# A change to a kernel

A Trainium2 kernel in raw Bass. Each change is traced through the code before it is run; then its result is given, and at the end why.

## The inputs

The reference program's inputs, by name, type and shape:

~~~text
L0_attn_hidden_states: float32 [8, 256, 128]
L0_attn_Wq: float32 [256, 128]
L0_attn_Wk: float32 [256, 128]
L0_attn_Wv: float32 [1024, 128]
L0_attn_Wo: float32 [128, 1024]
L0_ffn_mix_kernel: float32 [3, 128]
L0_ffn_W1: float32 [9, 128, 32]
L0_ffn_b1: float32 [9, 32]
L0_ffn_W2: float32 [9, 32, 128]
L0_ffn_b2: float32 [9, 128]
L0_ffn_Wo1: float32 [128, 32]
L0_ffn_bo1: float32 [32]
L0_ffn_Wo2: float32 [32, 9]
L0_ffn_bo2: float32 [9]
L0_ffn_gamma: float32 [128]
L0_ffn_beta: float32 [128]
~~~

## The kernel

This version passes the check below. Parts that the changes do not touch are left out, as marked.

~~~python
from contextlib import ExitStack
import concourse.bass as bass
from concourse import mybir
F32 = mybir.dt.float32
BF16 = mybir.dt.bfloat16
ALU = mybir.AluOpType
ACT = mybir.ActivationFunctionType
AX = mybir.AxisListType
P = 128
NSEQ, L, D = 8, 256, 128
NT = L // P
HEADS, FEAT, HD = 16, 16, 64
GROUP = 4
NG = HEADS // GROUP
HALF = HD // 2
PATHS, DM = 9, 32
HID = PATHS * DM
SLAB = 4
KCH = (PATHS + HID) // 3
QSLOT = (0, 0, 0, 1, 1, 2)
KSLOT = (0, 1, 2, 0, 1, 0)
NSLOT = len(QSLOT)
# ... lines 23 to 57 stand in the diff
    if not attends(t):
        dropped += ["v1", "v3"]
    if not prepares(t):
        dropped += ["axt", "q", "k", "v0", "v2"]
    return [n for n in FULL if n not in dropped]
def on_bank(names, b):
    return sum(BANK[n] == b for n in names)
def fills_before_step(b, t):
    n = 0
    for u in range(FIRST_LOOP if not isinstance(t, int) else t):
        n += on_bank(order(u), b)
    return n if isinstance(t, int) else (t - FIRST_LOOP) * on_bank(FULL, b) + n
def fills_before(name, t):
    b = BANK[name]
    return b, fills_before_step(b, t) + on_bank(order(t)[:order(t).index(name)], b)
def fills_through_last_out(t):
    b = BANK["ot"]
    return b, fills_before_step(b, t) - (0 if isinstance(t, int) and t > NSEQ else 1)
def macaron(nc, x_d, wq_d, wk_d, wv_d, wo_d, mix_d, w1_d, b1_d, w2_d, b2_d, wo1_d, bo1_d, wo2_d, bo2_d,
            gamma_d, beta_d, out_d):
    with ExitStack() as ctx:
# ... lines 79 to 91 left out
        wq_in = sb("wq_in", [P, NT, D])
        wk_in = sb("wk_in", [P, NT, D])
        wv_in = sb("wv_in", [P, 8, D])
# ... lines 95 to 99 left out
        w1 = sb("w1", [P, PATHS, DM])
        wo1 = sb("wo1", [P, DM])
        wo2_rows = sb("wo2_rows", [P, PATHS])
        wo2_diag = sb("wo2_diag", [P, SLAB, PATHS])
        w2 = sb("w2", [P, 3, D])
        w2_paths = sb("w2_paths", [3 * DM, 3, D])
        b1_rows = sb("b1_rows", [3 * DM, 3])
        b1_diag = sb("b1_diag", [3 * DM, 3, PATHS])
        b2 = sb("b2", [PATHS, D])
        bo1 = sb("bo1", [P, 1])
        bo2 = sb("bo2", [P, SLAB, PATHS])
        mix = sb("mix", [P, 3])
        gamma = sb("gamma", [P, D])
        beta = sb("beta", [P, D])
# ... lines 114 to 117 left out
        moments = sb("moments", [P, SLAB, 2])
        rstd = sb("rstd", [P, SLAB])
# ... lines 120 to 122 left out
        th = sb("th", [P, P])
# ... lines 124 to 136 left out
        a_moments = sb("a_moments", [P, NT, 2])
        a_rstd = sb("a_rstd", [P, NT])
# ... lines 139 to 159 left out
        mix_loaded = sem("mix_loaded")
        ffn_loaded = sem("ffn_loaded")
        gate_loaded = sem("gate_loaded")
        w2_loaded = sem("w2_loaded")
        bias_loaded = sem("bias_loaded")
        scale_loaded = sem("scale_loaded")
        qkv_loaded = sem("qkv_loaded")
# ... lines 167 to 173 left out
        in_moments = sem("in_moments")
        in_rstd = sem("in_rstd")
# ... lines 176 to 183 left out
        xb_ready = sem("xb_ready")
        x_new_ready = sem("x_new_ready")
        a_moments_ready = sem("a_moments_ready")
        a_rstd_ready = sem("a_rstd_ready")
# ... lines 188 to 204 left out
        stored = sem("stored")
# ... lines 206 to 212 left out
        def await_filled(eng, name, t=0):
            b, n = fills_before(name, t)
            eng.wait_ge(filled[b], n + 1)
            return G[b], emptied[b]
        def wait_apart(eng, *waits):
            values = [v if isinstance(v, int) else eng.to_reg(v) for _, v in waits]
            eng.wait_ge(x_loaded, 16)
            for (signal, _), v in zip(waits, values):
                eng.wait_ge(signal, v)
# ... lines 222 to 232 left out
                self.mark(ins)
                self.wait()
        block = ctx.enter_context(nc.Block())
        @block.sync
        def _(sp):
# ... lines 238 to 253 stand in the diff
            def load_next_x(t, seq):
                wait_apart(sp, (xn_ready, t + 1), (xb_ready, t + 1))
                load_x(seq)
            def store_out(t):
                wait_apart(sp, (x_new_ready, 2 * t + 2))
                sp.dma_start(out_d[t - 3].rearrange("(n p) d -> p n d", p=P),
                             x_new[:, NT:SLAB, :]).then_inc(stored, 16)
            def restack(t):
                if not (isinstance(t, int) and t == 0):
                    wait_apart(sp, (s_filled[0], 4 * t), (s_filled[1], 4 * t))
                for part in range(3):
                    for i, (stack, slots) in enumerate(((qs, QSLOT), (ks, KSLOT))):
                        sp.wait_ge(part_ready[part], 2 * t + i + 1)
                        for j in range(NSLOT):
                            if slots[j] == part:
                                sp.dma_start(stack[FEAT * j:FEAT * (j + 1), :].rearrange("f (r x) -> f r x", r=8),
# ... lines 270 to 276 left out
            with sp.Fori(3, NSEQ - 1) as t:
                load_next_x(t, t + 1)
                store_out(t)
                wait_apart(sp, (stored, 16 * (t - 2)))
                restack(t)
            load_next_x(NSEQ - 1, NSEQ - 1)
# ... lines 283 to 291 stand in the diff
        @block.gpsimd
        def _(pool):
            link = Chain(pool, pool_step)
            def select(v, compare, fill, base, pattern, channel, signal=None):
# ... lines 296 to 298 left out
                if signal is None:
                    link.mark(ins)
                else:
                    ins.then_inc(signal, 1)
# ... lines 303 to 305 left out
            def inverse_std(moments_t, rstd_t, ready, signal, t, j):
                wait_apart(pool, (ready, t + 1))
                link.then(pool.tensor_scalar(rstd_t[:, j], moments_t[:, j, 1], EPS_LN, 1.0, ALU.add, ALU.mult))
                pool.tensor_tensor(rstd_t[:, j], rstd_t[:, j], minus_half[:, j], ALU.pow).then_inc(signal, 1)
            def constants():
# ... lines 311 to 313 left out
                for p in range(PATHS):
                    pool.memset(descending[:, :, p:p + 1], float(PATHS - p))
                pool.memset(X[:, NT:SLAB, :], 0.0).then_inc(zeros_ready, 1)
                link.mark(pool.memset(wo2_diag[:, :, :], 1.0))
                select(wo2_diag[:, :, :], ALU.is_ge, 0.0, 0, [[-DM, SLAB], [0, PATHS]], 1)
# ... lines 319 to 323 left out
                pool.wait_ge(gate_loaded, 16 * 3)
                pool.tensor_tensor(wo2_diag[:, :, :], wo2_diag[:, :, :],
                                   wo2_rows[:, :].unsqueeze(1).to_broadcast([P, SLAB, PATHS]), ALU.mult)
                pool.wait_ge(bias_loaded, 16 * 3)
# ... lines 328 to 330 left out
                pool.wait_ge(scale_loaded, 16 * 2)
# ... lines 332 to 345 left out
            def residual(t):
                j = tiles(t)
                if isinstance(t, int) and t == 0:
                    pool.wait_ge(halves_ready, 1)
                else:
                    pool.wait_ge(x_new_ready, 2 * t)
                pool.wait_ge(xn_ready, t + 1)
                pool.tensor_tensor(xb[:, j, :], X[:, j, :],
                                   beta_half[:, :].unsqueeze(1).to_broadcast([P, j.stop - j.start, D]),
                                   ALU.add).then_inc(xb_ready, 1)
            def off_diagonal(t, g):
                n = (t - 1) * NG + g + 2
                wait_apart(pool, (squared[0], n), (squared[1], n))
                a = A[g % 2][:, 2, :, :]
                pool.tensor_scalar(a, a, 1.0, 1.0, ALU.add, ALU.mult).then_inc(off_ready, 1)
            def keep_residuals(t):
                if ends(t):
                    if not (isinstance(t, int) and t == 2):
                        b, n = fills_through_last_out(t)
                        wait_apart(pool, (emptied[b], n))
                    link.then(pool.tensor_scalar(x_res[:, :, :], x_kept[:, :, :], 1.0, 1.0, ALU.mult, ALU.mult))
                    pool.sem_inc(x_res_ready, 1)
                if attends(t):
                    wait_apart(pool, (x_new_ready, 2 * t - 1))
                    pool.tensor_scalar(x_kept[:, :, :], x_new[:, 0:NT, :], 1.0, 1.0, ALU.mult, ALU.mult)\
                        .then_inc(kept_ready, 1)
            def second_parts(t):
                for i in range(2):
                    b, n = fills_before("qk"[i], t)
                    waits = [(emptied[b], n + 1)]
                    if not (isinstance(t, int) and t == 0):
                        waits.append((stack_loaded, STACK_COUNT * t))
                    wait_apart(pool, *waits)
# ... lines 379 to 397 stand in the diff
                    off_diagonal(t, 0)
# ... lines 399 to 411 stand in the diff
            attention_constants()
            step(1)
            first = link.n
            with pool.Fori(FIRST_LOOP, NSEQ) as t:
                link.base, link.n = (t - FIRST_LOOP) * POOL_STEPS + first, 0
                step(t)
                assert link.n == POOL_STEPS
            link.base, link.n = first + POOL_STEPS * (NSEQ - FIRST_LOOP), 0
            for t in range(NSEQ, LAST + 1):
                step(t)
# ... lines 422 to 441 stand in the diff
                    src = g_[:, :]
                    if name in ("wq", "wk"):
                        dst, src = {"wq": wqT, "wk": wkT}[name][:, :, :, :], by_feature(g_)
                    elif name in ("wv0", "wv1"):
                        i = int(name[2])
                        dst = wvT[:, 512 * i:512 * i + 512]
                    else:
                        i = int(name[2])
                        dst, src = woT[:, 4 * i:4 * i + 4, :], src.rearrange("p (a b) -> p a b", b=P)
                    copy(dst, src).then_inc(done, 1)
            for signal in (squared[0], squared[1], num_ready, den_ready):
                act.sem_inc(signal, 1)
            def transposed_slab(t):
                g_, done = await_filled(act, "fxt", t)
# ... lines 456 to 459 left out
                s = slice(tiles(t).start // NT, tiles(t).stop // NT)
                copy(xT[:, s, 1:L + 1], g_[:, :].rearrange("p (s t) -> p s t", s=NT)[:, s, :]).then_inc(done, 1)
            def tanh(t):
                g_, done = await_filled(act, "th", t)
                if isinstance(t, int) and t == 0:
                    act.wait_ge(gate_loaded, 16 * 3)
                rows = slice(DM * tiles(t).start, DM * tiles(t).stop)
                act.activation(th[rows, :], g_[rows, 0:P], ACT.Tanh, bias=bo1[rows, 0:1]).then_inc(done, 1)
            def hidden_transposed(t, j):
                g_, done = await_filled(act, f"ht{j}", t)
                copy(hT[0:KCH, j, :], g_[0:KCH, 0:3 * P]).then_inc(done, 1)
            def square(t, g):
                n = (t - 1) * NG + g
                a = A[g % 2]
                for p, (dst, src) in enumerate(((a[:, 0, :, :], S[:, 0, :].rearrange("p (h q) -> p h q", h=GROUP)),
# ... lines 475 to 479 left out
                    act.activation(dst, src, ACT.Square, bias=1.0, scale=0.25).then_inc(squared[p], 1)
            def take_num(seq, g):
                act.wait_ge(av_done, seq * NG + g + 1)
                copy(num[:, g, :, :], N[:, :].rearrange("p (e q) -> p e q", e=2)).then_inc(num_ready, 1)
            def take_den(seq):
                act.wait_ge(av_done, (seq + 1) * NG)
                act.activation(den[:, :], Dn[:, 0:L], ACT.Identity, bias=eps[:, 0:1]).then_inc(den_ready, 1)
            def take_out(t):
                g_, done = await_filled(act, "o", t)
                copy(oT[:, :], g_[:, 0:L]).then_inc(done, 1)
# ... lines 490 to 493 left out
                        act.wait_ge(stack_loaded, STACK_COUNT * t)
                    copy(parts[:, i, 0, :], g_[:, :]).then_inc(part_ready[0], 1)
            def take_value(t, i):
                g_, done = await_filled(act, f"v{i}", t)
# ... lines 498 to 531 stand in the diff
                if prepares(t):
                    g_, done = await_filled(act, "axt", t)
                    copy(xaT[:, :], g_[:, 0:L]).then_inc(done, 1)
                if attends(t):
                    square(t, 3)
                if prepares(t):
                    first_parts(t)
                if attends(t):
                    take_num(t - 1, 2)
# ... lines 541 to 546 stand in the diff
                step(t)
            for t in range(NSEQ, LAST + 1):
                step(t)
        @block.vector
        def _(dve):
            link = Chain(dve, dve_step)
            def statistics(src, st, mo, tiles, signal):
                for i in tiles:
                    ins = dve.bn_stats(st[:, i, :], src[:, i, :])
                link.mark(ins)
                wait_apart(dve, (link.sem, link.base + link.n))
                for i in tiles:
                    ins = dve.bn_aggr(mo[:, i, :], st[:, i, :])
                ins.then_inc(signal, 1)
            def normalise(dst, src, mo, rs, tiles):
                for i in tiles:
                    ins = dve.tensor_scalar(dst[:, i, :], src[:, i, :], mo[:, i, 0:1], rs[:, i:i + 1],
# ... lines 564 to 573 stand in the diff
                statistics(X, stats, moments, tile_range(t), in_moments)
            def norm_in(t):
                dve.wait_ge(in_rstd, t + 1)
                normalise(xn, X, moments, rstd, tile_range(t)).then_inc(xn_ready, 1)
            def mix_tokens(t):
                b, n = fills_before("fxt", t)
                dve.wait_ge(emptied[b], n + 1)
                if isinstance(t, int) and t == 0:
                    dve.wait_ge(mix_loaded, 16)
                s = slice(tiles(t).start // NT, tiles(t).stop // NT)
                link.then(dve.tensor_scalar(xm[:, s, :], xT[:, s, 0:L], mix[:, 0:1], None, ALU.mult))
                link.then(dve.scalar_tensor_tensor(xm[:, s, :], xT[:, s, 1:L + 1], mix[:, 1:2], xm[:, s, :],
                                                   ALU.mult, ALU.add))
                dve.scalar_tensor_tensor(xm[:, s, :], xT[:, s, 2:L + 2], mix[:, 2:3], xm[:, s, :],
                                         ALU.mult, ALU.add).then_inc(xm_ready, 1)
            def choose_path(t):
                g_, done = await_filled(dve, "sc", t)
                j = tiles(t)
                n = j.stop - j.start
                if isinstance(t, int) and t == 0:
                    dve.wait_ge(gate_loaded, 16 * 3)
                dve.tensor_tensor(score[:, j, :], g_[:, 0:n * PATHS].rearrange("p (a b) -> p a b", b=PATHS),
                                  bo2[:, j, :], ALU.add).then_inc(done, 1)
                dve.wait_ge(done, fills_before("sc", t)[1] + 1)
                link.then(dve.tensor_reduce(best[:, j], score[:, j, :], AX.X, ALU.max))
                wide = best[:, j].unsqueeze(2).to_broadcast([P, n, PATHS])
                link.then(dve.tensor_tensor(hit[:, j, :], score[:, j, :], wide, ALU.is_ge))
                link.then(dve.tensor_tensor(hit[:, j, :], hit[:, j, :], descending[:, j, :], ALU.mult))
                link.then(dve.tensor_reduce(best[:, j], hit[:, j, :], AX.X, ALU.max))
                link.then(dve.tensor_tensor(hm[:, j, 0:PATHS], hit[:, j, :], wide, ALU.is_equal))
            def bias_rows():
                g_, done = await_filled(dve, "bias")
                dve.tensor_tensor(w2[0:PATHS, 0, :], g_[0:PATHS, 0:D], b2[:, :], ALU.add).then_inc(done, 1)
            def mask_hidden(t, j):
                g_, done = await_filled(dve, f"h{j}", t)
                dve.tensor_tensor(hm[:, j, PATHS:].rearrange("p (a b) -> p a b", b=DM),
                                  g_[:, 0:HID].rearrange("p (a b) -> p a b", b=DM),
                                  hm[:, j, 0:PATHS].unsqueeze(2).to_broadcast([P, PATHS, DM]),
                                  ALU.mult).then_inc(done, 1)
            def add_paths(t):
                g_, done = await_filled(dve, "w2", t)
                j = tiles(t)
                dve.tensor_tensor(z[:, j, :], g_[:, :].rearrange("p (a b) -> p a b", b=D)[:, j, :], xn[:, j, :],
                                  ALU.add).then_inc(done, 1)
                dve.wait_ge(done, fills_before("w2", t)[1] + 1)
                statistics(z, z_stats, z_moments, tile_range(t), z_moments_ready)
            def norm_out(t):
                dve.wait_ge(z_rstd_ready, t + 1)
                link.mark(normalise(zn, z, z_moments, z_rstd, tile_range(t)))
            def scale_out(t, half):
                if NT * half not in tile_range(t):
                    dve.wait_ge(x_new_ready, 2 * t + half)
                    dve.sem_inc(x_new_ready, 1)
                    return
                j = slice(NT * half, NT * (half + 1))
                if j.start == tiles(t).start:
                    link.wait()
                if isinstance(t, int) and t == 0:
                    dve.wait_ge(halves_ready, 1)
                link.then(dve.tensor_tensor(zn[:, j, :], zn[:, j, :],
                                            gamma_half[:, :].unsqueeze(1).to_broadcast([P, NT, D]), ALU.mult))
                if j.start == tiles(t).start:
                    dve.wait_ge(xb_ready, t + 1)
# ... lines 637 to 643 stand in the diff
                statistics(x_new, a_stats, a_moments, range(NT), a_moments_ready)
            def norm_seq(t):
                dve.wait_ge(a_rstd_ready, t + 1)
                normalise(xa, x_new, a_moments, a_rstd, range(NT)).then_inc(xa_ready, 1)
# ... lines 648 to 658 left out
            def mask_diagonal(t, g):
                n = (t - 1) * NG + g + 2
                if isinstance(n, int) and n == 2:
                    dve.wait_ge(const_ready, 1)
                dve.wait_ge(squared[0], n)
                dve.wait_ge(squared[1], n)
                a = A[g % 2][:, 0:2, :, :].rearrange("p b h q -> p (b h) q")
                dve.scalar_tensor_tensor(a, a, 1.0, causal[:, :].unsqueeze(1).to_broadcast([P, 2 * GROUP, P]),
                                         ALU.add, ALU.mult).then_inc(diag_ready, 1)
            def invert_den(seq):
                dve.wait_ge(den_ready, seq + 2)
                dve.reciprocal(rden[:, :], den[:, :]).then_inc(rden_ready, 1)
            def divide(t, i):
                g_, done = await_filled(dve, f"b{i}", t)
                dve.wait_ge(num_ready, (t - 2) * NG + 2 * i + 3)
                wide = g_[:, :].rearrange("p (g q) -> p g q", g=2).unsqueeze(2).to_broadcast([P, 2, 2, L])
                dve.tensor_tensor(yT[:, 2 * i:2 * i + 2, :, :], num[:, 2 * i:2 * i + 2, :, :], wide,
                                  ALU.mult).then_inc(done, 1)
# ... lines 677 to 700 stand in the diff
                if attends(t):
                    mask_diagonal(t, 0)
                add_paths(t)
                if attends(t):
                    mask_diagonal(t, 1)
                norm_out(t)
                scale_out(t, 0)
                if prepares(t):
                    norm_seq_statistics(t)
                scale_out(t, 1)
                if prepares(t):
# ... lines 712 to 718 stand in the diff
                    split_rest(t)
                if attends(t):
                    mask_diagonal(t, 3)
# ... lines 722 to 758 stand in the diff
            step(1)
            first = link.n
            with dve.Fori(FIRST_LOOP, NSEQ) as t:
                link.base, link.n = (t - FIRST_LOOP) * DVE_STEPS + first, 0
                step(t)
                assert link.n == DVE_STEPS, link.n
            link.base, link.n = first + DVE_STEPS * (NSEQ - FIRST_LOOP), 0
            for t in range(NSEQ, LAST + 1):
                step(t)
        @block.tensor
        def _(pe):
            pe.wait_ge(ident_ready, 1)
            def transpose_weights(*names):
                for name in names:
# ... lines 773 to 776 left out
                    else:
                        pe.wait_ge(qkv_loaded, 16 * 3)
                        sources = {"wq": [wq_in[:, c, :] for c in range(2)],
                                   "wk": [wk_in[:, c, :] for c in range(2)],
                                   "wv": [wv_in[:, c, :] for c in range(i, i + 4)]}[name[0:2]]
                    g_, done = await_bank(pe, name)
                    for c, src in enumerate(sources):
                        mm = pe.transpose(g_[:, P * c:P * (c + 1)], src, ident[:, :])
                    mm.then_inc(done, 1)
            def path_biases():
                pe.wait_ge(diag_weights_ready, 1)
                pe.wait_ge(bias_loaded, 16 * 3)
                g_, done = await_bank(pe, "bias")
# ... lines 790 to 793 left out
            def transpose_slab(t):
                pe.wait_ge(xn_ready, t + 1)
                g_, done = await_bank(pe, "fxt", t)
# ... lines 797 to 800 left out
            def gate_hidden(t):
                if isinstance(t, int) and t == 0:
                    pe.wait_ge(ffn_loaded, 16 * 2)
                pe.wait_ge(xm_ready, t + 1)
                g_, done = await_bank(pe, "th", t)
                for j in tile_range(t):
                    mm = pe.matmul(g_[DM * j:DM * (j + 1), 0:P], wo1[:, :], xm_tiles[:, P * j:P * (j + 1)],
                                   start=True, stop=True, skip_group_check=True)
                mm.then_inc(done, 1)
            def gate_scores(t):
                b, n = fills_before("th", t)
# ... lines 812 to 814 left out
                g_, done = await_bank(pe, "sc", t)
                j = tiles(t)
                rows = slice(DM * j.start, DM * j.stop)
                pe.matmul(g_[:, 0:PATHS * (j.stop - j.start)], th[rows, :],
                          wo2_diag[rows, j, :].rearrange("p j a -> p (j a)"), start=True, stop=True)\
                    .then_inc(done, 1)
            def path_hidden(t, j):
                g_, done = await_bank(pe, f"h{j}", t)
                pe.matmul(g_[:, 0:HID], xm_tiles[:, P * j:P * (j + 1)], w1[:, :, :].rearrange("p a b -> p (a b)"),
                          start=True, stop=True).then_inc(done, 1)
            def transpose_hidden(t, j):
                b, n = fills_before(f"h{j}", t)
                pe.wait_ge(emptied[b], n + 1)
                g_, done = await_bank(pe, f"ht{j}", t)
                for c in range(3):
                    mm = pe.transpose(g_[0:KCH, P * c:P * (c + 1)], hm[:, j, KCH * c:KCH * (c + 1)], ident[:, :])
                mm.then_inc(done, 1)
            def path_out(t):
# ... lines 833 to 839 stand in the diff
                    pe.wait_ge(emptied[b], n + 1)
                    for c in range(3):
                        mm = pe.matmul(g_[:, D * j:D * (j + 1)], hT[0:KCH, j, P * c:P * (c + 1)], w2[0:KCH, c, :],
                                       start=(c == 0), stop=(c == 2))
                mm.then_inc(done, 1)
            def scores(t, g):
                n = (t - 1) * NG + g
# ... lines 847 to 860 left out
            def values(seq, g):
                n = seq * NG + g
# ... lines 863 to 873 left out
                for e in range(3):
                    for key in range(NT):
                        for j in range(GROUP):
# ... lines 877 to 886 left out
                            first = key == 0 and (e < 2 or g == 0)
# ... lines 888 to 890 left out
            def spread_den(t, i):
                pe.wait_ge(rden_ready, t - 1)
                g_, done = await_bank(pe, f"b{i}", t)
                for k in range(2):
                    mm = pe.matmul(g_[:, L * k:L * (k + 1)], pick_row[:, 2 * i + k, :], rden[:, :], start=True,
                                   stop=True)
                mm.then_inc(done, 1)
            def project_out(t):
                g_, done = await_bank(pe, "o", t)
                for c in range(2 * NG):
                    if c % NG == 0:
                        b, n = fills_before(f"b{c // NG}", t)
                        pe.wait_ge(emptied[b], n + 1)
                    mm = pe.matmul(g_[:, 0:L], woT[:, c, :], yT[:, c // 2, c % 2, :], start=(c == 0),
                                   stop=(c == 2 * NG - 1))
                mm.then_inc(done, 1)
            def transpose_out(t):
                b, n = fills_before("o", t)
                pe.wait_ge(emptied[b], n + 1)
                g_, done = await_bank(pe, "ot", t)
                for i in range(NT):
                    mm = pe.transpose(g_[:, P * i:P * (i + 1)], oT[:, P * i:P * (i + 1)], ident[:, :])
                mm.then_inc(done, 1)
            def transpose_seq(t):
                pe.wait_ge(xa_ready, t + 1)
                g_, done = await_bank(pe, "axt", t)
                for i in range(NT):
                    mm = pe.transpose(g_[:, P * i:P * (i + 1)], xa[:, i, :], ident[:, :])
                mm.then_inc(done, 1)
            def project_qk(t):
                b, n = fills_before("axt", t)
# ... lines 922 to 927 left out
                    mm.then_inc(done, 1)
            def project_v(t, i):
                g_, done = await_bank(pe, f"v{i}", t)
                pe.matmul(g_[:, :], xaT[:, P * (i // 2):P * (i // 2 + 1)],
# ... lines 932 to 985 stand in the diff
                if prepares(t):
                    project_qk(t)
                if attends(t):
                    values(t - 1, 2)
# ... lines 990 to 1005 stand in the diff
                step(t)
            for t in range(NSEQ, LAST + 1):
                step(t)
DVE_STEPS = 13
# ... lines 1010 to 1013 left out
def kernel(**inputs):
# ... lines 1015 to 1024 left out
    args.append(nc.dram_tensor("out_0_dram", (NSEQ, L, D), _mybir.dt.float32, kind="ExternalOutput").ap())
# ... lines 1026 to 1028 left out
~~~

## The check

Each version is built for the chip and then run in the instruction-level simulator with its race detector on. The run must end, and the outputs must be finite and agree with the reference within bounds. A version can fail by a data race, a semaphore race, a deadlock, NaN or inf, wrong values, a read of memory that it has not written, or a refusal by the build. The simulator fills memory that was never written with NaN and refuses most reads of bytes that still belong to an earlier tile.

## Change 1, to the kernel above

~~~diff
--- before.py
+++ after.py
@@ -23,35 +23,35 @@
 STACK_COUNT = 16 * 2 * NSLOT
 EPS_LN = 1e-5
 EPS_DEN = 1e-12
-LAST = NSEQ + 2
+LAST = NSEQ + 1
 FULL = ["fxt", "th", "v1", "sc", "v3", "h0", "h1", "h2", "h3", "ht0", "ht1", "ht2", "ht3", "b0", "b1",
         "w2", "o", "axt", "ot", "q", "k", "v0", "v2"]
-ENDING = ["fxt", "th", "sc", "b0", "b1", "o", "h0", "ot", "h1", "ht0", "ht1", "w2"]
-FIRST = ["fxt", "wq", "wk", "th", "sc", "h0", "h1", "wv0", "ht0", "ht1", "wv1", "bias", "w2", "wo0", "wo1",
-         "axt", "q", "k", "v0", "v2"]
+OUT = ["b0", "b1", "o", "ot"]
+FIRST = ["fxt", "th", "sc", "h0", "h1", "ht0", "ht1", "bias", "w2", "wq", "wk", "wv0", "wv1",
+         "axt", "q", "k", "v0", "v2", "wo0", "wo1"]
 BANK = {"fxt": 0, "th": 1, "v1": 2, "sc": 0, "v3": 1, "h0": 2, "h1": 0, "h2": 1, "h3": 2,
         "ht0": 0, "ht1": 1, "ht2": 2, "ht3": 0, "b0": 1, "b1": 2, "w2": 0, "o": 1, "axt": 2, "ot": 0,
         "q": 1, "k": 2, "v0": 0, "v2": 1,
-        "wq": 1, "wk": 2, "wv0": 1, "wv1": 0, "bias": 1, "wo0": 1, "wo1": 2}
+        "wq": 1, "wk": 2, "wv0": 0, "wv1": 1, "bias": 2, "wo0": 2, "wo1": 0}
 NBANK = 3
 FIRST_LOOP = 2
 def ends(t):
-    return not isinstance(t, int) or 2 <= t <= NSEQ + 1
+    return not isinstance(t, int) or t >= 2
 def attends(t):
     return not isinstance(t, int) or 1 <= t <= NSEQ
 def prepares(t):
     return not isinstance(t, int) or t < NSEQ
 def tiles(t):
-    if not isinstance(t, int) or FIRST_LOOP <= t < NSEQ:
+    if not isinstance(t, int) or t >= FIRST_LOOP and t != NSEQ:
         return slice(0, SLAB)
-    return slice(NT, SLAB) if t in (NSEQ, LAST) else slice(0, NT)
+    return slice(NT, SLAB) if t == NSEQ else slice(0, NT)
 def tile_range(t):
     return range(tiles(t).start, tiles(t).stop)
 def order(t):
     if isinstance(t, int) and t == 0:
         return FIRST
-    if isinstance(t, int) and t == NSEQ + 1:
-        return ENDING
+    if isinstance(t, int) and t == LAST:
+        return OUT + [n for n in FULL if n not in OUT + ["v1", "v3", "axt", "q", "k", "v0", "v2"]]
     dropped = [f"{h}{j}" for h in ("h", "ht") for j in range(SLAB) if j not in tile_range(t)]
     if not ends(t):
         dropped += ["b0", "b1", "o", "ot"]
@@ -238,16 +238,26 @@
             def load_x(t):
                 sp.dma_start(X[:, 0:NT, :], x_d[t].rearrange("(n p) d -> p n d", p=P)).then_inc(x_loaded, 16)
             load_x(0)
-            sp.dma_start(mix[:, :], mix_d.rearrange("k d -> d k"), allow_slow_non_contiguous=True)\
-              .then_inc(mix_loaded, 16)
-            for dst, src in ((wo1[:, :], wo1_d),
-                             (w1[:, :, :], w1_d.rearrange("p d m -> d p m"))):
-                sp.dma_start(dst, src, allow_slow_non_contiguous=True).then_inc(ffn_loaded, 16)
-            for dst, src in ((wq_in[:, :, :], wq_d.rearrange("(c p) d -> p c d", p=P)),
-                             (wk_in[:, :, :], wk_d.rearrange("(c p) d -> p c d", p=P)),
-                             (wv_in[:, :, :], wv_d.rearrange("(c p) d -> p c d", p=P))):
-                sp.dma_start(dst, src).then_inc(qkv_loaded, 16)
+            w2_rows = w2_d.rearrange("p m d -> (p m) d")
             wo_heads = wo_d.rearrange("d (h e f) -> e d h f", h=HEADS, e=2)
+            for dst, src, signal in (
+                    (mix[:, :], mix_d.rearrange("k d -> d k"), mix_loaded),
+                    (wo1[:, :], wo1_d, ffn_loaded),
+                    (w1[:, :, :], w1_d.rearrange("p d m -> d p m"), ffn_loaded),
+                    (wo2_rows[:, :], bass.AP(wo2_d.tensor, 0, [[0, SLAB], [PATHS, DM], [1, PATHS]]), gate_loaded),
+                    (bo1[:, :], bass.AP(bo1_d.tensor, 0, [[0, SLAB], [1, DM], [1, 1]]), gate_loaded),
+                    (bo2[:, :, :], bass.AP(bo2_d.tensor, 0, [[0, P], [0, SLAB], [1, PATHS]]), gate_loaded),
+                    (b1_rows[:, :], b1_d.rearrange("(c r) m -> (r m) c", c=3), bias_loaded),
+                    (w2_paths[:, :, :], w2_rows.rearrange("(c r) d -> r c d", c=3), bias_loaded),
+                    (b2[:, :], b2_d, bias_loaded),
+                    (w2[PATHS:KCH, 0, :], w2_rows[0:KCH - PATHS, :], w2_loaded),
+                    (w2[0:KCH, 1:3, :], w2_rows[KCH - PATHS:, :].rearrange("(c r) d -> r c d", c=2), w2_loaded),
+                    (gamma[:, :], bass.AP(gamma_d.tensor, 0, [[0, P], [1, D]]), scale_loaded),
+                    (beta[:, :], bass.AP(beta_d.tensor, 0, [[0, P], [1, D]]), scale_loaded),
+                    (wq_in[:, :, :], wq_d.rearrange("(c p) d -> p c d", p=P), qkv_loaded),
+                    (wk_in[:, :, :], wk_d.rearrange("(c p) d -> p c d", p=P), qkv_loaded),
+                    (wv_in[:, :, :], wv_d.rearrange("(c p) d -> p c d", p=P), qkv_loaded)):
+                sp.dma_start(dst, src, allow_slow_non_contiguous=True).then_inc(signal, 16)
             for e in range(2):
                 sp.dma_start(wo_in[:, e, :, :].rearrange("p g (j f) -> p (g j) f", f=HALF), wo_heads[e])\
                   .then_inc(wo_loaded, 16)
@@ -283,9 +293,9 @@
             store_out(NSEQ - 1)
             restack(NSEQ - 1)
             store_out(NSEQ)
-            for t, half in ((LAST - 1, 0), (LAST, 1)):
-                sp.wait_ge(x_new_ready, 2 * t + 1 + half)
-                sp.dma_start(out_d[t - 3].rearrange("(n p) d -> p n d", p=P),
+            for half in range(2):
+                sp.wait_ge(x_new_ready, 2 * LAST + 1 + half)
+                sp.dma_start(out_d[NSEQ - 2 + half].rearrange("(n p) d -> p n d", p=P),
                              x_new[:, NT * half:NT * (half + 1), :]).then_inc(stored, 16)
             sp.wait_ge(stored, 16 * NSEQ)
             sp.wait_ge(stack_loaded, STACK_COUNT * NSEQ)
@@ -379,19 +389,16 @@
                     pool.tensor_scalar(parts[:, i, 1, :], rest[:, i, :], 1.0, 1.0, ALU.mult, ALU.mult)\
                         .then_inc(part_ready[1], 1)
             def step(t):
-                residual(t)
-                keep_residuals(t)
+                if isinstance(t, int) and t == LAST:
+                    keep_residuals(t)
+                    inverse_std(moments, rstd, in_moments, in_rstd, t, tiles(t))
+                    residual(t)
+                else:
+                    residual(t)
+                    keep_residuals(t)
                 z_job = lambda: inverse_std(z_moments, z_rstd, z_moments_ready, z_rstd_ready, t, tiles(t))
                 in_job = lambda: inverse_std(moments, rstd, in_moments, in_rstd, t + 1, tiles(t + 1))
-                if isinstance(t, int) and t == NSEQ:
-                    z_job()
-                    in_job()
-                    for g in range(NG):
-                        off_diagonal(t, g)
-                    return
-                if isinstance(t, int) and t > NSEQ:
-                    if t < LAST:
-                        in_job()
+                if isinstance(t, int) and t == LAST:
                     z_job()
                     return
                 if attends(t):
@@ -399,13 +406,16 @@
                 z_job()
                 if attends(t):
                     off_diagonal(t, 1)
-                inverse_std(a_moments, a_rstd, a_moments_ready, a_rstd_ready, t, slice(0, NT))
+                if prepares(t):
+                    inverse_std(a_moments, a_rstd, a_moments_ready, a_rstd_ready, t, slice(0, NT))
                 if attends(t):
                     off_diagonal(t, 2)
-                in_job()
+                if prepares(t):
+                    in_job()
                 if attends(t):
                     off_diagonal(t, 3)
-                second_parts(t)
+                if prepares(t):
+                    second_parts(t)
             inverse_std(moments, rstd, in_moments, in_rstd, 0, tiles(0))
             constants()
             step(0)
@@ -422,20 +432,6 @@
         @block.scalar
         def _(act):
             copy = lambda out, src: act.activation(out, src, ACT.Copy)
-            w2_rows = w2_d.rearrange("p m d -> (p m) d")
-            for dst, src, signal in (
-                    (wo2_rows[:, :], bass.AP(wo2_d.tensor, 0, [[0, SLAB], [PATHS, DM], [1, PATHS]]), gate_loaded),
-                    (bo1[:, :], bass.AP(bo1_d.tensor, 0, [[0, SLAB], [1, DM], [1, 1]]), gate_loaded),
-                    (bo2[:, :, :], bass.AP(bo2_d.tensor, 0, [[0, P], [0, SLAB], [1, PATHS]]), gate_loaded),
-                    (b1_rows[:, :], b1_d.rearrange("(c r) m -> (r m) c", c=3), bias_loaded),
-                    (b2[:, :], b2_d, bias_loaded),
-                    (w2_paths[:, :, :], w2_rows.rearrange("(c r) d -> r c d", c=3), bias_loaded),
-                    (w2[PATHS:KCH, 0, :], w2_rows[0:KCH - PATHS, :], w2_loaded),
-                    (w2[0:KCH, 1, :], w2_rows[KCH - PATHS:2 * KCH - PATHS, :], w2_loaded),
-                    (w2[0:KCH, 2, :], w2_rows[2 * KCH - PATHS:3 * KCH - PATHS, :], w2_loaded),
-                    (gamma[:, :], bass.AP(gamma_d.tensor, 0, [[0, P], [1, D]]), scale_loaded),
-                    (beta[:, :], bass.AP(beta_d.tensor, 0, [[0, P], [1, D]]), scale_loaded)):
-                act.dma_start(dst, src, allow_slow_non_contiguous=True).then_inc(signal, 16)
             def take_weights(*names):
                 for name in names:
                     g_, done = await_filled(act, name)
@@ -498,34 +494,30 @@
                 copy(V[:, i // 2, 512 * (i % 2):512 * (i % 2) + 512], g_[:, :]).then_inc(done, 1)
             def step(t):
                 first = isinstance(t, int) and t == 0
-                late = isinstance(t, int) and t >= NSEQ
+                last = isinstance(t, int) and t == LAST
+                if last:
+                    take_den(t - 2)
+                    take_num(t - 2, 3)
+                    take_out(t)
                 transposed_slab(t)
-                if first:
-                    take_weights("wq", "wk")
-                if ends(t):
+                if ends(t) and not last:
                     take_den(t - 2)
                 tanh(t)
-                if ends(t):
+                if ends(t) and not last:
                     take_num(t - 2, 3)
                 if attends(t):
                     take_value(t, 1)
                     take_value(t, 3)
-                if first:
-                    take_weights("wv0")
-                if late and t == NSEQ + 1:
-                    take_out(t)
                 for j in tile_range(t):
                     hidden_transposed(t, j)
                 if first:
-                    take_weights("wv1", "wo0", "wo1")
-                if late and t == NSEQ:
-                    take_out(t)
+                    take_weights("wq", "wk", "wv0", "wv1")
                 if attends(t):
                     square(t, 0)
                     square(t, 1)
                     take_num(t - 1, 0)
                     square(t, 2)
-                if ends(t) and not late:
+                if ends(t) and not last:
                     take_out(t)
                 if attends(t):
                     take_num(t - 1, 1)
@@ -541,6 +533,8 @@
                 if prepares(t):
                     take_value(t, 0)
                     take_value(t, 2)
+                if first:
+                    take_weights("wo0", "wo1")
             step(0)
             step(1)
             with act.Fori(FIRST_LOOP, NSEQ) as t:
@@ -564,10 +558,11 @@
                                             ALU.subtract, ALU.mult)
                 return ins
             def norm_in_statistics(t):
-                if not (isinstance(t, int) and t > NSEQ):
+                last = isinstance(t, int) and t == LAST
+                if not last:
                     dve.wait_ge(x_loaded, 16 * t + 16)
                 if not isinstance(t, int) or t > FIRST_LOOP:
-                    b, n = fills_before("ot", t - 1)
+                    b, n = fills_before("ot", t if last else t - 1)
                     dve.wait_ge(emptied[b], n + 1)
                 elif t == FIRST_LOOP:
                     dve.wait_ge(zeros_ready, 1)
@@ -637,7 +632,7 @@
                 if half == 0 and not (isinstance(t, int) and t == 0):
                     dve.wait_ge(kept_ready, min(t, NSEQ) if isinstance(t, int) else t)
                 if half == 1 and isinstance(t, int) and t >= NSEQ:
-                    dve.wait_ge(stored, 16 * (NSEQ - 3 if t == NSEQ else NSEQ - 1))
+                    dve.wait_ge(stored, 16 * (t - 3))
                 dve.tensor_tensor(x_new[:, j, :], zn[:, j, :], xb[:, j, :], ALU.add).then_inc(x_new_ready, 1)
             def norm_seq_statistics(t):
                 dve.wait_ge(x_new_ready, 2 * t + 1)
@@ -677,24 +672,26 @@
             def add_attention(t):
                 g_, done = await_filled(dve, "ot", t)
                 dve.wait_ge(x_res_ready, t - 1)
-                dve.wait_ge(xb_ready, t + 1)
-                j = slice(NT, SLAB) if not isinstance(t, int) else tiles(t + 1) if t >= NSEQ else slice(NT, SLAB)
+                dve.wait_ge(xb_ready, min(t, NSEQ) + 1 if isinstance(t, int) else t + 1)
+                j = slice(0, NT) if isinstance(t, int) and t == NSEQ else slice(NT, SLAB)
                 dve.tensor_tensor(X[:, j, :], g_[:, 0:L].rearrange("p (a b) -> p a b", b=D),
                                   x_res[:, :, :], ALU.add).then_inc(done, 1)
             def step(t):
+                last = isinstance(t, int) and t == LAST
+                if last:
+                    invert_den(t - 2)
+                    divide(t, 0)
+                    divide(t, 1)
+                    add_attention(t)
+                    norm_in_statistics(t)
+                    norm_in(t)
                 mix_tokens(t)
-                if isinstance(t, int) and t == NSEQ:
-                    step_8(t)
-                    return
-                if isinstance(t, int) and t == NSEQ + 1:
-                    step_9(t)
-                    return
                 choose_path(t)
                 for j in tile_range(t):
                     mask_hidden(t, j)
                 if isinstance(t, int) and t == 0:
                     bias_rows()
-                if ends(t):
+                if ends(t) and not last:
                     invert_den(t - 2)
                     divide(t, 0)
                     divide(t, 1)
@@ -712,7 +709,7 @@
                     norm_seq(t)
                 if attends(t):
                     mask_diagonal(t, 2)
-                if ends(t):
+                if ends(t) and not last:
                     add_attention(t)
                 if prepares(t):
                     norm_in_statistics(t + 1)
@@ -722,37 +719,6 @@
                 if prepares(t):
                     norm_in(t + 1)
                     third_parts(t)
-            def step_8(t):
-                choose_path(t)
-                for j in tile_range(t):
-                    mask_hidden(t, j)
-                invert_den(t - 2)
-                divide(t, 0)
-                divide(t, 1)
-                add_paths(t)
-                norm_out(t)
-                scale_out(t, 0)
-                scale_out(t, 1)
-                add_attention(t)
-                norm_in_statistics(t + 1)
-                mask_diagonal(t, 0)
-                norm_in(t + 1)
-                for g in range(1, NG):
-                    mask_diagonal(t, g)
-            def step_9(t):
-                invert_den(t - 2)
-                choose_path(t)
-                divide(t, 0)
-                divide(t, 1)
-                mask_hidden(t, 0)
-                add_attention(t)
-                norm_in_statistics(t + 1)
-                mask_hidden(t, 1)
-                norm_in(t + 1)
-                add_paths(t)
-                norm_out(t)
-                scale_out(t, 0)
-                scale_out(t, 1)
             norm_in_statistics(0)
             norm_in(0)
             step(0)
@@ -833,7 +799,7 @@
                 if isinstance(t, int) and t == 0:
                     b, n = fills_before("bias", 0)
                     pe.wait_ge(emptied[b], n + 1)
-                    pe.wait_ge(w2_loaded, 16 * 3)
+                    pe.wait_ge(w2_loaded, 16 * 2)
                 g_, done = await_bank(pe, "w2", t)
                 for j in tile_range(t):
                     b, n = fills_before(f"ht{j}", t)
@@ -932,54 +898,48 @@
                           wvT[:, 512 * (i % 2):512 * (i % 2) + 512], start=True, stop=True).then_inc(done, 1)
             def step(t):
                 first = isinstance(t, int) and t == 0
-                late = isinstance(t, int) and t == NSEQ
+                last = isinstance(t, int) and t == LAST
+                if last:
+                    values(t - 2, 3)
+                    spread_den(t, 0)
+                    spread_den(t, 1)
+                    project_out(t)
+                    transpose_out(t)
                 transpose_slab(t)
-                if first:
-                    transpose_weights("wq", "wk")
-                if ends(t):
+                if ends(t) and not last:
                     values(t - 2, 3)
                 gate_hidden(t)
                 if attends(t):
                     project_v(t, 1)
                 gate_scores(t)
-                if isinstance(t, int) and t == NSEQ + 1:
-                    step_9(t)
-                    return
                 if attends(t):
                     project_v(t, 3)
                 for j in tile_range(t):
                     path_hidden(t, j)
-                if first:
-                    transpose_weights("wv0")
                 for j in tile_range(t):
                     transpose_hidden(t, j)
                 if first:
-                    transpose_weights("wv1")
                     path_biases()
-                if ends(t):
+                if ends(t) and not last:
                     spread_den(t, 0)
-                if attends(t) and not late:
+                if attends(t):
                     scores(t, 0)
-                if ends(t):
+                if ends(t) and not last:
                     spread_den(t, 1)
                 path_out(t)
                 if first:
-                    transpose_weights("wo0", "wo1")
-                if late:
-                    project_out(t)
-                    scores(t, 0)
-                    transpose_out(t)
+                    transpose_weights("wq", "wk", "wv0", "wv1")
                 if attends(t):
                     scores(t, 1)
                     values(t - 1, 0)
                     scores(t, 2)
-                if ends(t) and not late:
+                if ends(t) and not last:
                     project_out(t)
                 if attends(t):
                     values(t - 1, 1)
                 if prepares(t):
                     transpose_seq(t)
-                if ends(t) and not late:
+                if ends(t) and not last:
                     transpose_out(t)
                 if attends(t):
                     scores(t, 3)
@@ -990,16 +950,8 @@
                 if prepares(t):
                     project_v(t, 0)
                     project_v(t, 2)
-            def step_9(t):
-                spread_den(t, 0)
-                spread_den(t, 1)
-                project_out(t)
-                path_hidden(t, 0)
-                transpose_out(t)
-                path_hidden(t, 1)
-                transpose_hidden(t, 0)
-                transpose_hidden(t, 1)
-                path_out(t)
+                if first:
+                    transpose_weights("wo0", "wo1")
             step(0)
             step(1)
             with pe.Fori(FIRST_LOOP, NSEQ) as t:
~~~

### Trace

1. The diff, in its order.
   - Constants: `LAST` becomes 9. `ENDING` gives way to `OUT`, `FIRST` is reordered, and `wv0`, `wv1`, `bias`, `wo0`, `wo1` change bank. `ends`, `tiles` and `order` change.
   - SP: takes over ACT's eleven parameter loads. `w2` chunks 1 and 2 become one DMA, making two on `w2_loaded`. The last two stores both wait on step 9.
   - Pool: step 9 runs `keep_residuals`, `inverse_std`, `residual`, then `z_job`. Step 8 becomes the ordinary step.
   - ACT: the DMAs go, weights move later, and step 9 begins with den, num and out.
   - DVE: statistics waits, the `stored` count, `add_attention` halves, and removal of `step_8` and `step_9`.
   - PE: `w2_loaded` 16 * 2, the new step order, and removal of `step_9`.

2. Do the merged loads cover `w2`? `KCH` = 297 // 3 = 99 and `PATHS` = 9. `w2[PATHS:KCH, 0, :]` takes rows 0..89. `w2_rows[KCH - PATHS:, :]` has 288 - 90 = 198 rows, so c=2 gives two chunks of 99. The PE waits `w2_loaded, 16 * 2`, the full total. Gate (3), bias (3), scale (2), qkv (3) and ffn (2) also match their printed waits. `w2_rows` is now defined in the SP block, where its printed uses are. SP DMAs touch only SBUF and DRAM. This closes.

3. Does the fill order at step 0 match each engine? `FIRST` by bank: bank 0 gets fxt, sc, h1, ht0, w2, wv0, v0, wo1; bank 1 gets th, ht1, wq, wv1, q, v2; bank 2 gets h0, bias, wk, axt, k, wo0. The PE runs fxt, th, sc, h0, h1, ht0, ht1, `path_biases`, `path_out`, wq..wv1, axt, q, k, v0, v2, wo0, wo1, the same sequence. ACT takes fxt, th, ht0, ht1, the four weights, axt, parts, v0, v2, wo; DVE takes sc, h0, h1, bias, w2, q, k. No consumer is inverted.

4. Are the transposed weights written before use? v0 refills bank 0 after wv0, so its bank wait covers `wvT[:, 0:512]`. v2 refills bank 1 after wv1, which covers the upper half before v1 in step 1. wo0 and wo1 are the last fills of banks 2 and 0, and step 1's v1 and fxt refill those banks. q and k come after wv1 and axt on banks that held wq and wk. Closed for the bank-wait rule; lines 922 to 927 are left out.

5. Step 9 order: `OUT` then fxt, th, sc, h0..h3, ht0..ht3, w2. The PE runs values, b0, b1, o, ot, then exactly that tail. ACT runs den, num, o, fxt, th, ht; DVE runs b0, b1, ot, statistics, sc, h0..h3, w2. They agree. In step 8 the list is fxt, th, v1, sc, v3, h2, h3, ht2, ht3, b0, b1, w2, o, ot, so ot is the final bank 0 fill. `fills_through_last_out(9)` subtracts 0, which fits.

6. Can step 9 deadlock? Pool's `keep_residuals(9)` waits for ot of step 8 and gives `x_res_ready` its eighth count (steps 2..9); `add_attention(9)` waits t - 1 = 8 and `xb_ready` 9, which residuals 0..8 supply. Then `in_moments` has 10 counts (0; 1..8 from steps 0..7; 9), and Pool waits for 10. `in_rstd` reaches 10, `xn_ready` 10, and `residual(9)` needs `x_new_ready` 18, met after step 8. The chain ends.

7. Does `norm_in_statistics(8)` hang on `x_loaded` 144? Nine loads are issued: 0..7 plus the repeat in `load_next_x(NSEQ - 1, NSEQ - 1)`. 9 * 16 = 144. That dummy load writes `X[:, 0:NT]`, and DVE waits for it in step 7, before `add_attention(8)` writes the same half. `residual(8)` reads only tiles 2..3, and the step 9 half waits for `xb_ready` 9. Statistics at step 9 waits for the ot count that `add_attention(9)` increments. The X accesses are ordered.

8. Are the output halves right? `add_attention(8)` puts sequence 6 in tiles 0..1 and `add_attention(9)` puts 7 in tiles 2..3; `tiles(9)` is 0..3. The stores go to `out_d[6]` and `out_d[7]` on `x_new_ready` 19 and 20. Tiles 0..1 of `x_new` are overwritten only after `kept_ready` 8. The arithmetic closes.

9. Which increments can meet the `stored` waits? DVE at half 1 has `dve.wait_ge(stored, 16 * (t - 3))`. At t = 8 this is 80: stores for steps 3..7. The next store, `store_out(8)`, needs `x_new_ready` 18, which comes after that wait, so only those five can count.

10. At t = 9 the count is 96, meant to be stores 3..8. But `scale_out(9, 0)` runs first, and its final add raises `x_new_ready` to 19. SP's last loop waits `2 * LAST + 1 + half` = 19 for half 0 and then issues the `out_d[6]` store, `.then_inc(stored, 16)`. DVE's wait for 96 comes later, in `scale_out(9, 1)`. So a seventh store may already be incrementing `stored` while DVE waits.

11. Is `store_out(8)` known complete before that seventh store is issued? SP issues `store_out(8)`, then waits only on `x_new_ready` 19; its `stored` wait (16 * NSEQ) follows both final stores. DVE has waited only to 80. Neither step 9's Pool lines nor its printed ACT and PE lines wait on `stored`. Nothing printed orders store six before store seven.

12. Does the shared SP queue order them? The Trainium skill's DMA page says completion is not FIFO per issuing engine, and that two DMAs in flight sharing a semaphore let the later one's early engine increments fill the count. Thus 80 + 10 from store six + 6 from store seven reaches 96. DVE then writes `x_new[:, NT:SLAB, :]`, which store six still reads. The old code waited 16 * 7 with no further store able to be issued; the new count loses that.

13. Remaining places: the mid-loop wait `wait_apart(sp, (stored, 16 * (t - 2)))` counts every store issued so far, for instance 16 at t = 3 and 64 at t = 6. The final wait for 128 counts all eight. `take_num(7, 3)` follows ACT's `take_out(8)`, whose PE source waited for both divides, so `num` is ordered. No second fault appears.

14. Weighing: bank orders, counts, shapes and output indices close. The one fault is step 9's wait for `stored` 96, which different stores can meet. Whether stale bytes are actually lost depends on timing, since store six is issued long before. A detector that reasons from ordering should still report the wait, unless it treats one queue's DMAs as completing in order. The forecast is a semaphore race on `stored`, ahead of the data race on `x_new` that it permits.

Verdict before the run: it fails with a semaphore race (chance of passing: 29 in 100).

### Result

The version failed with a semaphore race.

~~~text
SemaphoreRace: DVE (I-1327) waits for semaphore $155 stored >= 96, which can be met by SP (I-234) (incremented it to 96) and also by SP (I-236) (incremented it to 112): on hardware the wait may pass after either.
~~~

## Trying a fix

Steps 10 to 12 found this fault. DVE I-1327 is the `stored` wait for 96 in `scale_out(9, 1)`; SP I-234, reaching 96, is `store_out(8)`, and SP I-236, reaching 112, is the `out_d[6]` store released by `x_new_ready` 19.

~~~diff
--- before.py
+++ after.py
@@ -632,5 +632,5 @@
                 if half == 0 and not (isinstance(t, int) and t == 0):
                     dve.wait_ge(kept_ready, min(t, NSEQ) if isinstance(t, int) else t)
-                if half == 1 and isinstance(t, int) and t >= NSEQ:
+                if j.start == tiles(t).start and isinstance(t, int) and t >= NSEQ:
                     dve.wait_ge(stored, 16 * (t - 3))
                 dve.tensor_tensor(x_new[:, j, :], zn[:, j, :], xb[:, j, :], ALU.add).then_inc(x_new_ready, 1)
~~~

At step 9 the wait for 96 moves to half 0, before the add that raises `x_new_ready` to 19, so only six stores can count; half 1 follows it on DVE. Step 8 still waits for 80 at half 1. `store_out(8)` needs only `x_new_ready` 18, so no new deadlock is expected. The chief risk is a fault in the rewritten step 8 or 9 that the first stop hid. Chance of passing: 86 in 100.

The patched version passed the check.

The run confirms that no race or deadlock remains under the check; the patched version was not run on a chip. The patch cures the fault: the 96 wait now precedes the add that raises `x_new_ready` to 19. It gives up an overlap: in step 9 the half 0 add, which writes tiles 0..1, now waits for the store of `out_d[5]`, which reads tiles 2..3. No other printed `stored` wait needs mending.

## Why change 1 failed

The rule that decides the case: an increment that a wait for at least a count did not count is safe when it is ordered after the wait, or after the increments that the wait counted. The seventh store's was ordered after neither. The Trainium skill's DMA page gives the reason on a chip, where a later DMA's increments can fill the count before an earlier DMA has landed.

The passing kernel waited for 112 at its step 10. All seven stores issued by then were counted, and the eighth needed an `x_new_ready` of 22, which came only after the wait.

The trace in hindsight. Steps 10 to 12 decided it, and they hold. The recounts hold too: 80 after stores 3..7, 96 after 3..8, 112 with `out_d[6]`, and 19 from `2 * LAST + 1 + half`. The result settles the doubt in step 14 about one queue: the checker does not take SP's stores as completing in order. Step 7's nine loads rest partly on the SP lines left out between the first load and the loop, and step 4 names its own left-out lines. The early pass and the data race in step 12 were not shown by a run; the patched version rules both out, since its wait precedes the issue.

To carry over. When a change moves a wait on a shared DMA completion semaphore, or a DMA that increments it, check every increment that the wait does not count. Each must be ordered after the wait, or after the increments that the wait counts.
